# A change to a kernel

A Trainium2 kernel in raw Bass. Each change is traced through the code before it is run; then its result is given, and at the end why.

## The inputs

From the reference program:

~~~python
kernel_name = 'mk_xattn_ffn_d4_seqx_r8_f945d0'
~~~

The reference program's inputs, by name, type and shape:

~~~text
x: float32 [32, 128, 128]
ctx_768: float32 [32, 128, 96]
L0_xattn_Wv: float32 [64, 128]
L0_xattn_bv: float32 [64]
L0_xattn_Wt: float32 [64, 96]
L0_xattn_bt: float32 [64]
L0_ffn_router_w: float32 [8, 128]
L0_ffn_actor_w1: float32 [50, 128]
L0_ffn_actor_b1: float32 [50]
L0_ffn_actor_w2: float32 [6, 50]
L0_ffn_actor_b2: float32 [6]
L0_ffn_gate_w: float32 [8, 336, 128]
L0_ffn_up_w: float32 [8, 336, 128]
L0_ffn_down_w: float32 [8, 128, 336]
L1_xattn_Wq: float32 [128, 128]
L1_xattn_bq: float32 [128]
L1_xattn_Wk: float32 [96, 128]
L1_xattn_bk: float32 [128]
L1_xattn_Wv: float32 [96, 128]
L1_xattn_bv: float32 [128]
L1_ffn_Wr: float32 [128, 8]
L1_ffn_W1: float32 [8, 128, 512]
L1_ffn_W2: float32 [8, 512, 128]
L2_xattn_Wq: float32 [128, 128]
L2_xattn_bq: float32 [128]
L2_xattn_Wk: float32 [96, 128]
L2_xattn_bk: float32 [128]
L2_xattn_Wv: float32 [96, 128]
L2_xattn_bv: float32 [128]
L2_xattn_Wo: float32 [128, 128]
L2_xattn_bo: float32 [128]
L2_ffn_gate_W: float32 [8, 128]
L2_ffn_w1_e: float32 [8, 128, 512]
L2_ffn_w3_e: float32 [8, 128, 512]
L2_ffn_w2_e: float32 [8, 512, 128]
L2_ffn_w1_s: float32 [8, 128, 64]
L2_ffn_w3_s: float32 [8, 128, 64]
L2_ffn_w2_s: float32 [8, 64, 128]
L3_xattn_Wq: float32 [128, 128]
L3_xattn_bq: float32 [128]
L3_xattn_Wk: float32 [128, 96]
L3_xattn_bk: float32 [128]
L3_xattn_Wv: float32 [128, 96]
L3_xattn_bv: float32 [128]
L3_xattn_Wo: float32 [128, 128]
L3_xattn_bo: float32 [128]
L3_ffn_Wr: float32 [128, 8]
L3_ffn_br: float32 [8]
L3_ffn_W1: float32 [8, 128, 256]
L3_ffn_b1: float32 [8, 256]
L3_ffn_W2: float32 [8, 256, 128]
L3_ffn_b2: float32 [8, 128]
~~~

## The kernel

This version passes the check below. Parts that the changes do not touch are left out, as marked.

~~~python
from contextlib import ExitStack
import concourse.bass as bass
from concourse import mybir
ALU = mybir.AluOpType
ACT = mybir.ActivationFunctionType
AX = mybir.AxisListType
F32 = mybir.dt.float32
U32 = mybir.dt.uint32
P = 128
GROUPS = 8
T = 4
N = T * P
# ... lines 13 to 19 left out
LN_EPS, COS_EPS = 1e-5, 1e-8
# ... lines 21 to 34 left out
STEPS = GROUPS // 2
ROUNDS = [(1, 0), (1, 4), (2, 0), (2, 4), (3, 0), (3, 4)]
MAX_TILES = 40
LIST = STEPS * N
# ... lines 39 to 49 left out
ROUTED = [[(L, u, j) for j in range(MAX_TILES)] for u, (L, g0) in enumerate(ROUNDS)]
SHARED = [[(2, None, (g, t)) for g in range(g0, g0 + STEPS) for t in range(T)] for g0 in (0, 4)]
SEGMENTS = [ROUTED[0], ROUTED[1], SHARED[0], ROUTED[2], SHARED[1], ROUTED[3], ROUTED[4], ROUTED[5]]
TILES = [tile for segment in SEGMENTS for tile in segment]
FIRST = [sum(map(len, SEGMENTS[:k])) for k in range(len(SEGMENTS) + 1)]
ROUTED_NO = [sum(u is not None for _, u, _ in TILES[:n]) for n in range(len(TILES) + 1)]
GATED_NO = [sum(L == 2 for L, _, _ in TILES[:n]) for n in range(len(TILES) + 1)]
ROUND_END = [FIRST[k + 1] for k in (0, 1, 3, 5, 6, 7)]
# ... lines 58 to 64 stand in the diff
        self.per = [per] * units if isinstance(per, int) else list(per) + [0] * (units - len(per))
        self.base = [reps * sum(self.per[:L]) for L in range(units)]
    def at(self, layer, g, k):
        return g * self.per[layer] + (self.base[layer] + self.credit + k)
def build(nc, d, out):
    with ExitStack() as ctx:
# ... lines 71 to 74 left out
        def semaphore(name):
# ... lines 76 to 85 left out
        before = const[:, P + 4:P + 68].rearrange("p (e j) -> p e j", j=EXPERTS)
# ... lines 87 to 174 left out
        gate_back = sb("gate_back", [P, 2, T])
# ... lines 176 to 194 left out
        yg = ytmp
# ... lines 196 to 205 left out
        G, U, X = up[0:3]
# ... lines 207 to 223 left out
        proj_read = signal("proj_read", [4, 2, 2, 2])
        kv_read = signal("kv_read", [0, 1, 0, 0])
        kbd_done = signal("kbd_done", [0, 0, 1, 1])
# ... lines 227 to 234 left out
        xnT_done = norm_signals("xnT_done")
        x2T_done = signal("x2T_done", [1, 0, 1, 0])
# ... lines 237 to 251 left out
        aoT_done = signal("aoT_done", [0, 0, T, T])
        wo_done = signal("wo_done", [0, 0, 1, 1])
        bo_done = signal("bo_done", [0, 0, 1, 1])
        resid = signal("resid", 1)
        logits = signal("logits", 1)
        lg_done = signal("lg_done", 1)
# ... lines 258 to 278 left out
        rstep = signal("rstep", [0, 4, 4, 4])
# ... lines 280 to 282 left out
        gathered = [signal(f"gathered{s}", [0, 0, 16 * T, 16 * T, 16 * T]) for s in range(2)]
        cstep = signal("cstep", [0, 0, 1, 1, 1])
        combined = signal("combined", [0, 0, 1, 1, 1], 1)
        zeroed = semaphore("zeroed")
        xsT_psum, xsT_done = semaphore("xsT_psum"), semaphore("xsT_done")
        tile_g, tile_h = semaphore("tile_g"), semaphore("tile_h")
        tile_u, tile_t, tile_w = semaphore("tile_u"), semaphore("tile_t"), semaphore("tile_w")
# ... lines 290 to 295 left out
        def up_bank(L, i, which=0):
# ... lines 297 to 327 left out
        def around(S):
            n, r = divmod(S, PAIRS)
            group = lambda m: CHAIN[m] if 0 <= m < len(CHAIN) else None
            return group(n), group(n - 1), group(n + 1), r
# ... lines 332 to 341 left out
        def round_stored(eng, u):
            for r, stored in enumerate(y_stored):
                eng.wait_ge(stored, 16 * len(range(r, ROUTED_NO[ROUND_END[u]], RING)))
# ... lines 345 to 354 left out
        LN1, LN2 = 0, 1
        block = ctx.enter_context(nc.Block())
        @block.sync
        def _(sp):
# ... lines 359 to 417 left out
            def load_tile(n):
                L, u, j = TILES[n]
# ... lines 420 to 426 left out
            def load_weights(n):
                L, u, j = TILES[n]
# ... lines 429 to 482 left out
        def _(pe):
# ... lines 484 to 487 left out
            def transpose_norm(K, g, w):
                pe.wait_ge(xn_done[w].sem, xn_done[w].at(K, g, 1))
                rows, to = xn2 if K and w == LN2 else xn, D if K < 2 else X
                for t in range(T):
                    mm = pe.transpose(to[:, t * P:(t + 1) * P], rows[:, t, :], ident)
                mm.then_inc(xnT_psum[w].sem, 1)
# ... lines 494 to 507 left out
            def cosine_products(K, g):
                pe.wait_ge(proj_read.sem, proj_read.at(K, g, 4))
# ... lines 510 to 523 left out
            def scores1(g):
                pe.wait_ge(proj_read.sem, proj_read.at(1, g, 2))
# ... lines 526 to 540 left out
            def project_q(K, g):
                pe.wait_ge(xnT_done[LN1].sem, xnT_done[LN1].at(K, g, 1))
                pe.matmul(X[:, :], wq[:, K - 1, :], xnT[:, :], start=True, stop=True).then_inc(proj.sem, 1)
            def project_k(K, g):
                pe.wait_ge(proj_read.sem, proj_read.at(K, g, 1))
                pe.wait_ge(ctx2_loaded[g % 2], 16 * (CHAIN.index((K, g)) // 2 + 1))
                pe.matmul(X[:, :], wk[:, K - 1, :], ctxT2[:, g % 2, :], start=True, stop=True).then_inc(proj.sem, 1)
            def project_v(K, g):
                pe.wait_ge(kbd_done.sem, kbd_done.at(K, g, 1))
# ... lines 550 to 552 left out
            def scores(K, g, r):
                t = r // 2
                if r == 0:
                    pe.wait_ge(proj_read.sem, proj_read.at(K, g, 1))
                    pe.wait_ge(kbd_done.sem, kbd_done.at(K, g, 1))
# ... lines 558 to 564 left out
            def transpose_probs(K, g, r, i):
                q = 2 * r + i
                pe.wait_ge(exp_done.sem, exp_done.at(K, g, q + 1))
                pe.wait_ge(probT_done.sem, probT_done.at(K, g, q))
                for h in range(T):
                    mm = pe.transpose(B4[:, h, :], prob[:, q % 4, h, :], ident)
                mm.then_inc(probT_psum.sem, 1)
            def weigh_values(K, g, r):
                t = r // 2
                if r == 0:
                    pe.wait_ge(proj_read.sem, proj_read.at(K, g, 2))
                pe.wait_ge(probT_done.sem, probT_done.at(K, g, 2 * r + 2))
                if r % 2 == 0:
                    pe.wait_ge(ao_done.sem, ao_done.at(K, g, t))
                for i in range(2):
                    j = 2 * (r % 2) + i
                    cols = slice(32 * j, 32 * j + 32)
                    mm = pe.matmul(D[cols, :], va[:, g % 2, t, cols], probT[:, i, :, :].rearrange("p i q -> p (i q)"),
                                   start=True, stop=True)
                if r % 2:
                    mm.then_inc(av_done.sem, 1)
            def spread_sums(K, g, t):
                pe.wait_ge(rs_wide.sem, rs_wide.at(K, g, t + 1))
                pe.matmul(X[:, 0:P], rwide[:, t % 2, :], ident,
                          start=True, stop=True).then_inc(rs_psum.sem, 1)
            def project_out(K, g):
                pe.wait_ge(aoT_done.sem, aoT_done.at(K, g, T))
                for t in range(T):
                    mm = pe.matmul(X4[:, t, :], aoT[:, t * P:(t + 1) * P], wo[:, K - 2, :], start=True, stop=True)
                mm.then_inc(wo_done.sem, 1)
            def route(K, g):
                pe.wait_ge(xnT_done[LN2].sem, xnT_done[LN2].at(K, g, 1))
                if K == 2:
                    pe.wait_ge(x2T_done.sem, x2T_done.at(K, g, 1))
# ... lines 599 to 603 left out
            def places(K, g):
                pe.wait_ge(mask_done.sem, mask_done.at(K, g, 1))
                pe.sem_inc(alone, 1)
                to = D if K < 2 else X
                pe.matmul(to[:, 0:T * EXPERTS], earlier, mask[:, :, :].rearrange("p t e -> p (t e)"),
                          start=True, stop=True, skip_group_check=True)
                for t in range(T):
                    mm = pe.matmul(to[:, (t + 1) * EXPERTS:(T + 1) * EXPERTS].rearrange("p (u e) -> p u e", e=EXPERTS),
                                   ones[:, :], mask[:, t, :].unsqueeze(1).to_broadcast([P, T - t, EXPERTS]),
                                   start=False, stop=True, skip_group_check=True)
                mm.then_inc(place_psum.sem, 1)
# ... lines 615 to 648 left out
            def up_product(g, i):
                if i == 0:
                    pe.wait_ge(x2T_done.sem, x2T_done.at(0, g, 1))
# ... lines 652 to 676 left out
            def transpose_rows(n):
                r = ROUTED_NO[n]
                if n == 0 or TILES[n - 1][1] != TILES[n][1]:
# ... lines 680 to 685 left out
            def tile_up(n):
                L, u, j = TILES[n]
                w = weights_of(n)
                if u is None:
                    g, t = j
                    if t == 0:
                        pe.wait_ge(x2T_done.sem, x2T_done.at(2, g, 1))
                        pe.wait_ge(shared_loaded, 3 * 16)
                    rows = x2T[:, g % 4, t * P:(t + 1) * P]
                else:
                    r = ROUTED_NO[n]
                    pe.wait_ge(xsT_done, r + 1)
# ... lines 698 to 710 stand in the diff
                    mm.then_inc(tile_u, 1)
            def tile_down(n, turned):
                L, u, j = TILES[n]
                w = weights_of(n)
                pe.wait_ge(tile_h, n + 1)
                if n:
# ... lines 717 to 719 left out
                for c in range(HIDDEN[L] // P):
                    mm = pe.matmul(YT, hT[:, n % 2, c * P:(c + 1) * P],
                                   w[:, DOWN_AT[L] + c * P:DOWN_AT[L] + (c + 1) * P],
                                   start=(c == 0), stop=(c == HIDDEN[L] // P - 1))
                mm.then_inc(tile_y, 1)
            def tile_turns(turns):
                for down, rows, up_ in turns:
                    if down is not None:
                        tile_down(down, ROUTED_NO[down + DEPTH if rows is not None else
                                                  (up_ + 1 if up_ is not None else down + 1)])
                    if rows is not None and TILES[rows][1] is not None:
                        transpose_rows(rows)
                    if up_ is not None:
                        tile_up(up_)
            def step(g):
                if g < STEPS:
# ... lines 736 to 738 left out
                for turns, p in step_slots(g - STEPS):
                    tile_turns(turns)
                    pre(1, g, p)
            def slot(S):
                now, behind, ahead, r = around(S)
                last, _, _, rl = around(S - 1)
                first, second = slot_turns(S)
                if now:
# ... lines 747 to 807 stand in the diff
        @block.scalar
        def _(act):
            act.wait_ge(w_loaded, W0_DMAS)
            for K in (1, 2, 3):
                scale = float(P) ** -0.5 if K == 1 else float(HD) ** -0.5
                ins = act.activation(bqs[:, K - 1:K], bq[:, K - 1:K], ACT.Copy, scale=scale)
            ins.then_inc(started, 1)
            act.wait_ge(started, 2)
            def evacuate_norm(K, g, w):
                act.wait_ge(xnT_psum[w].sem, xnT_psum[w].at(K, g, 1))
                rows, out_ = (D, xnT) if K < 2 else (X, xnT2 if w == LN2 else xnT)
                act.activation(out_[:, :], rows[:, :], ACT.Copy).then_inc(xnT_done[w].sem, 1)
                if w == LN2 and K in (0, 2):
                    act.activation(x2T[:, g % 2 if K == 0 else g % 4, :], rows[:, :], ACT.Copy).then_inc(x2T_done.sem, 1)
            def read_projections(K, g):
                act.wait_ge(proj.sem, proj.at(K, g, 1))
                if K == 0:
                    act.activation(vT, D[0:HID0, :], ACT.Identity, bias=bv0[:, 0:1]).then_inc(proj_read.sem, 1)
                    act.activation(vsq, D[0:HID0, :], ACT.Square, bias=bv0[:, 0:1]).then_inc(proj_read.sem, 1)
                    act.wait_ge(proj.sem, proj.at(K, g, 2))
                    act.activation(tT, A[0:HID0, :], ACT.Copy).then_inc(proj_read.sem, 1)
                    act.activation(tsq, A[0:HID0, :], ACT.Square).then_inc(proj_read.sem, 1)
                    return
                act.activation(qT[:, 0, :], D[:, :], ACT.Identity, bias=bqs[:, K - 1:K], scale=float(P) ** -0.5)\
                    .then_inc(proj_read.sem, 1)
                act.wait_ge(proj.sem, proj.at(K, g, 2))
                act.activation(kT, A[:, :], ACT.Copy).then_inc(proj_read.sem, 1)
            def exponentials1(g):
                act.wait_ge(nmax_done.sem, nmax_done.at(1, g, 1))
                for t in range(T):
                    ins = act.activation(prob[:, 0, t, :], A4[:, t, :], ACT.Exp, bias=nmax[:, 0, t:t + 1],
                                         accum_out=sums[:, 0, t:t + 1])
                ins.then_inc(exp_done.sem, 1)
            def read_queries(K, g):
                act.wait_ge(proj.sem, proj.at(K, g, 1))
                act.activation(qT[:, g % 2, :], X[:, :], ACT.Identity, bias=bqs[:, K - 1:K], scale=float(HD) ** -0.5)\
                    .then_inc(proj_read.sem, 1)
            def spread_keys(K, g):
                act.wait_ge(proj.sem, proj.at(K, g, 2))
                for i in range(4):
                    ins = act.activation(kbd[:, g % 2, i, :], X[:, :], ACT.Copy, scale=head_mask[:, i:i + 1])
                ins.then_inc(kbd_done.sem, 1)
            def read_values(K, g):
                act.wait_ge(proj.sem, proj.at(K, g, 3))
                act.activation(va[:, g % 2, :, :], X4[:, :, :], ACT.Copy).then_inc(proj_read.sem, 1)
            def exponentials(K, g, r, i):
                q = 2 * r + i
                t, j = q // 4, q % 4
                act.wait_ge(nmax_done.sem, nmax_done.at(K, g, q + 1))
                for h in range(T):
                    ins = act.activation(prob[:, q % 4, h, :], scores_in[i][:, h, :], ACT.Exp, bias=nmax[:, i, h:h + 1],
                                         accum_out=sums[:, t % 2, T * j + h:T * j + h + 1])
                ins.then_inc(exp_done.sem, 1)
            def evacuate_probs(K, g, r, i):
                act.wait_ge(probT_psum.sem, probT_psum.at(K, g, 2 * r + i + 1))
                act.activation(probT[:, i, :, :], B4[:, :, :], ACT.Copy).then_inc(probT_done.sem, 1)
            def exp_logits(K, g):
                act.wait_ge(dl_done.sem, dl_done.at(K, g, 1))
                act.activation(ex[:, :, :], dl[:, :, :], ACT.Exp).then_inc(ex_done.sem, 1)
# ... lines 867 to 900 left out
            def tile_hidden(n):
                L = TILES[n][0]
                act.wait_ge(tile_g, n + 1)
                if L == 3:
                    for c in range(HIDDEN[L] // P):
                        ins = act.activation(hT[:, n % 2, c * P:(c + 1) * P], up_of(n)[:, c * P:(c + 1) * P], ACT.Relu,
                                             bias=weights_of(n)[:, B1_AT + c:B1_AT + c + 1])
                    ins.then_inc(tile_h, 1)
                elif L == 2:
                    act.activation(tg[:, n % 2, :], G[:, :], ACT.Tanh, scale=0.5).then_inc(tile_t, 1)
                else:
                    act.activation(hT[:, n % 2, :], up_of(n)[:, :], ACT.Relu).then_inc(tile_h, 1)
            def tile_turns(turns):
                for _, _, up_ in turns:
                    if up_ is not None:
                        tile_hidden(up_)
            def step(g):
                if g < STEPS:
                    for p in range(PRE_LEN[1]):
                        pre(1, g, p)
                    return
                for turns, p in step_slots(g - STEPS):
                    pre(1, g, p)
                    tile_turns(turns)
            def slot(S):
# ... lines 926 to 953 stand in the diff
        @block.vector
        def _(dve):
            dve.memset(ctxT2[C:C + 1, :, :], 1.0).then_inc(started, 1)
            dve.wait_ge(started, 2)
            dve.wait_ge(w_loaded, W0_DMAS)
# ... lines 959 to 961 left out
            def norm_moments(K, g, w):
                if w == LN1 and K == 1:
                    dve.wait_ge(x_added.sem, x_added.at(0, g, EXPERTS))
                if w == LN1 and K > 1:
                    dve.wait_ge(combined.sem, combined.at(K, g, 1))
                if w == LN2:
                    dve.wait_ge(resid.sem, resid.at(K, g, 1))
                dve.wait_ge(mom_done[w].sem, mom_done[w].at(K, g, 0))
                dve.sem_inc(alone, 1)
                for t in range(T):
                    ins = dve.bn_stats(stats[:, w, t, :], x[:, g, t, :])
                ins.then_inc(stats_done[w].sem, 1)
                dve.wait_ge(stats_done[w].sem, stats_done[w].at(K, g, 1))
                dve.sem_inc(alone, 1)
                for t in range(T):
                    ins = dve.bn_aggr(moments[:, w, t, :], stats[:, w, t, :])
                ins.then_inc(mom_done[w].sem, 1)
            def normalize(K, g, w):
                dve.wait_ge(rstd_done[w].sem, rstd_done[w].at(K, g, 1))
                rows = xn2 if K and w == LN2 else xn
                if K and w == LN2 and (K, g) != (1, 0):
                    dve.wait_ge(scattered.sem, scattered.at(K, g, 0))
                for t in range(T):
                    ins = dve.tensor_scalar(rows[:, t, :], x[:, g, t, :], moments[:, w, t, 0:1], rstd[:, w, t:t + 1],
                                            ALU.subtract, ALU.mult)
                ins.then_inc(xn_done[w].sem, 1)
            def cosine(K, g, p):
# ... lines 989 to 991 left out
                if p == 6:
                    dve.wait_ge(cos_psum.sem, cos_psum.at(K, g, 3))
                    for t in range(T):
                        ins = dve.tensor_scalar(rden[:, t, :], D4[:, t, :], norm[:, t:t + 1], 1.0 / COS_EPS,
                                                ALU.mult, ALU.min)
                    ins.then_inc(cos_dve.sem, 1)
                    dve.wait_ge(cos_dve.sem, cos_dve.at(K, g, 1))
                    dve.tensor_tensor(tmp[:, :, :], A4[:, :, :], rden, ALU.mult).then_inc(cos_dve.sem, 1)
                    dve.wait_ge(cos_dve.sem, cos_dve.at(K, g, 2))
                    dve.tensor_tensor(x[:, g, :, :], x[:, g, :, :], tmp[:, :, :], ALU.add).then_inc(resid.sem, 1)
# ... lines 1002 to 1014 left out
            def invert_sums(K, g, t):
                dve.wait_ge(exp_done.sem, exp_done.at(K, g, 4 * t + 4))
                dve.reciprocal(rsum[:, t % 2, :], sums[:, t % 2, :]).then_inc(rsum_done.sem, 1)
                dve.wait_ge(rsum_done.sem, rsum_done.at(K, g, t + 1))
                dve.tensor_copy(rwide[:, t % 2, :].rearrange("p (h d) -> p h d", d=HD),
                                rsum[:, t % 2, :].unsqueeze(2).to_broadcast([P, HEADS, HD])).then_inc(rs_wide.sem, 1)
            def pick_heads(K, g, t):
                dve.wait_ge(av_done.sem, av_done.at(K, g, t + 1))
                dve.tensor_tensor(ao[:, :, :], D4[:, :, :], head_mask.unsqueeze(2).to_broadcast([P, 4, P]),
                                  ALU.mult).then_inc(ao_done.sem, 1)
# ... lines 1025 to 1030 stand in the diff
            def add_attention(K, g):
                dve.wait_ge(wo_done.sem, wo_done.at(K, g, 1))
                dve.wait_ge(bo_done.sem, bo_done.at(K, g, 1))
                dve.tensor_tensor(x[:, g, :, :], x[:, g, :, :], X4[:, :, :], ALU.add).then_inc(resid.sem, 1)
            def add_attention1(K, g):
                dve.wait_ge(av_done.sem, av_done.at(K, g, 1))
                dve.reciprocal(rsum[:, 0, 0:T], sums[:, 0, 0:T]).then_inc(rsum_done.sem, 1)
                dve.wait_ge(rsum_done.sem, rsum_done.at(K, g, 1))
                dve.tensor_tensor(tmp[:, :, :], D4[:, :, :], rsum[:, 0, 0:T].unsqueeze(2).to_broadcast([P, T, P]),
                                  ALU.mult).then_inc(ao_done.sem, 1)
                dve.wait_ge(ao_done.sem, ao_done.at(K, g, 1))
                dve.tensor_tensor(x[:, g, :, :], x[:, g, :, :], tmp[:, :, :], ALU.add).then_inc(resid.sem, 1)
            def gate_start(K, g):
                dve.wait_ge(logits.sem, logits.at(K, g, 1))
                lgp = (B if K < 2 else X)[:, 0:T * EXPERTS].rearrange("p (t e) -> p t e", t=T)
                if K == 3:
                    dve.tensor_tensor(lg[:, :, :], lgp, br3[:, :].unsqueeze(1).to_broadcast([P, T, EXPERTS]),
                                      ALU.add).then_inc(lg_done.sem, 1)
                else:
                    dve.tensor_copy(lg[:, :, :], lgp).then_inc(lg_done.sem, 1)
                dve.wait_ge(lg_done.sem, lg_done.at(K, g, 1))
# ... lines 1052 to 1060 left out
            def find_k(K, g):
# ... lines 1062 to 1064 left out
                dve.scalar_tensor_tensor(out=al[:, :, :], in0=alp, scalar=0.5,
                                         in1=ab2[:, :].unsqueeze(1).to_broadcast(wide),
                                         op0=ALU.mult, op1=ALU.add).then_inc(gstep.sem, 1)
# ... lines 1068 to 1075 left out
                dve.scalar_tensor_tensor(out=al[:, :, :], in0=aeq[:, :, :], scalar=-64.0,
                                         in1=iota1.unsqueeze(1).to_broadcast(wide),
                                         op0=ALU.mult, op1=ALU.add).then_inc(gstep.sem, 1)
# ... lines 1079 to 1081 left out
                dve.scalar_tensor_tensor(out=wsel[:, :, :], in0=rank[:, :, :], scalar=-64.0,
                                         in1=kk[:, :].unsqueeze(2).to_broadcast([P, T, EXPERTS]),
                                         op0=ALU.add, op1=ALU.is_lt).then_inc(gstep.sem, 1)
            def gate_finish(K, g):
# ... lines 1086 to 1088 left out
                if K == 0:
                    dve.wait_ge(ex_done.sem, ex_done.at(K, g, 1))
                    dve.tensor_tensor(wsel[:, :, :], wsel[:, :, :], ex[:, :, :], ALU.mult).then_inc(gstep.sem, 1)
                else:
                    dve.wait_ge(ex_done.sem, ex_done.at(K, g, 1))
                    dve.scalar_tensor_tensor(out=wsel[:, :, :], in0=rank[:, :, :], scalar=2.0, in1=ex[:, :, :],
                                             op0=ALU.is_lt, op1=ALU.mult).then_inc(gstep.sem, 1)
# ... lines 1096 to 1101 left out
                dve.scalar_tensor_tensor(out=gstat[:, :, :] if K else gates[:, g % 2, :, :],
                                         in0=wsel[:, :, :], scalar=GATE_SCALE[K],
                                         in1=grec[:, :].unsqueeze(2).to_broadcast(wide),
                                         op0=ALU.mult, op1=ALU.mult).then_inc(gates_done.sem, 1)
            def rank_sum(K, g):
                dve.wait_ge(rank_pool.sem, rank_pool.at(K, g, 2))
                dve.tensor_reduce(rank[:, :, :].rearrange("p t e -> p (t e)"),
                                  gt[:, :, :, :].rearrange("p t e j -> p (t e) j"), AX.X, ALU.add)\
# ... lines 1110 to 1113 left out
            def find_rows(K, g):
                dve.wait_ge(place_psum.sem, place_psum.at(K, g, 1))
                wide, rows = [P, T, EXPERTS], D if K < 2 else X
                dve.tensor_tensor(place[:, :, :], rows[:, 0:T * EXPERTS].rearrange("p (t e) -> p t e", t=T),
                                  next_row[:, :].unsqueeze(1).to_broadcast(wide), ALU.add).then_inc(rstep.sem, 1)
                dve.wait_ge(rstep.sem, rstep.at(K, g, 1))
                dve.tensor_tensor(next_row[:, :], next_row[:, :], rows[:, T * EXPERTS:(T + 1) * EXPERTS], ALU.add)\
                    .then_inc(rstep.sem, 1)
                dve.wait_ge(gates_done.sem, gates_done.at(K, g, 1))
                for s in range(2):
                    dve.scalar_tensor_tensor(out=pick[:, s, :, :], in0=rank[:, :, :], scalar=float(s),
                                             in1=place[:, :, :], op0=ALU.is_equal, op1=ALU.mult)
                    ins = dve.scalar_tensor_tensor(out=pick[:, 2 + s, :, :], in0=rank[:, :, :], scalar=float(s),
                                                   in1=gstat[:, :, :], op0=ALU.is_equal, op1=ALU.mult)
                ins.then_inc(rstep.sem, 1)
                dve.wait_ge(rstep.sem, rstep.at(K, g, 3))
                dve.tensor_reduce(picked[:, :, :].rearrange("p s t -> p (s t)"),
                                  pick[:, :, :, :].rearrange("p s t e -> p (s t) e"), AX.X, ALU.add)\
                    .then_inc(rstep.sem, 1)
                dve.wait_ge(rstep.sem, rstep.at(K, g, 4))
                dve.tensor_copy(routes[:, g, :, :], picked[:, :, :])
                dve.tensor_copy(pos_now[:, :, :], picked[:, 0:2, :]).then_inc(pos_done.sem, 1)
            def recall(K, g):
# ... lines 1137 to 1152 stand in the diff
                    norm_moments(K, g, LN1)
                if p == 1:
                    normalize(K, g, LN1)
                if K == 0:
                    cosine(K, g, p)
                else:
# ... lines 1159 to 1165 left out
                if p == n:
                    norm_moments(K, g, LN2)
                if p == n + 1:
                    normalize(K, g, LN2)
                if p == n + 3:
                    gate_start(K, g)
                if p == n + 4:
                    rank_sum(K, g)
                    if K == 0:
                        dve.wait_ge(act_pool.sem, act_pool.at(K, g, 1))
                        dve.tensor_scalar(ay2, ay2, GELU_C, 1.0, ALU.mult, ALU.add).then_inc(act_dve.sem, 1)
                if K == 0 and p == n + 5:
                    dve.wait_ge(act1.sem, act1.at(K, g, 2))
                    dve.scalar_tensor_tensor(out=aa, in0=ath, scalar=1.0, in1=ay, op0=ALU.add, op1=ALU.mult)\
# ... lines 1180 to 1214 left out
            def make_table(u):
# ... lines 1216 to 1219 left out
                dve.wait_ge(pos_done.sem, pos_done.at(ROUNDS[u][0], ROUNDS[u][1] + STEPS - 1, 1))
# ... lines 1221 to 1225 left out
                dve.tensor_reduce(ntile[:, :], tcmp, AX.X, ALU.add).then_inc(tstep.sem, 1)
                after(3)
                dve.tensor_tensor(ncmp, ntile[:, :].unsqueeze(1).to_broadcast([P, EXPERTS, EXPERTS]),
                                  before, ALU.mult).then_inc(tstep.sem, 1)
                after(4)
                dve.tensor_reduce(tprev[:, :], ncmp, AX.X, ALU.add).then_inc(tstep.sem, 1)
                after(5)
                dve.tensor_tensor(tend[:, :], tprev[:, :], ntile[:, :], ALU.add).then_inc(tstep.sem, 1)
# ... lines 1234 to 1237 left out
                dve.tensor_tensor(jcmp2, jcmp, ntile[:, :].unsqueeze(1).to_broadcast(per_tile),
                                  ALU.mult).then_inc(tstep.sem, 1)
                after(8)
                dve.tensor_reduce(tile_e[:, :], jcmp, AX.X, ALU.add)
                dve.tensor_reduce(tile_o[:, :], jcmp2, AX.X, ALU.add).then_inc(tstep.sem, 1)
# ... lines 1243 to 1245 left out
                dve.scalar_tensor_tensor(out=tile_r[:, :], in0=tile_e[:, :], scalar=float(LIST // P),
                                         in1=tile_k[:, :], op0=ALU.mult, op1=ALU.add).then_inc(tstep.sem, 1)
# ... lines 1248 to 1252 left out
            def tile_result(n):
                L, u, j = TILES[n]
# ... lines 1255 to 1269 left out
            def tile_gated(n):
                k = GATED_NO[n] + 1
                dve.wait_ge(tile_t, k)
                dve.scalar_tensor_tensor(out=tg[:, n % 2, :], in0=tg[:, n % 2, :], scalar=1.0, in1=G[:, :],
                                         op0=ALU.add, op1=ALU.mult).then_inc(tile_w, 1)
                dve.wait_ge(tile_w, k)
                dve.wait_ge(tile_u, k)
                dve.tensor_tensor(hT[:, n % 2, :], tg[:, n % 2, :], U[:, :], ALU.mult).then_inc(tile_h, 1)
            def tile_turns(turns):
                for down, rows, up_ in turns:
                    if rows is not None and TILES[rows][1] is not None:
                        r = ROUTED_NO[rows]
                        dve.wait_ge(xsT_psum, r + 1)
                        dve.tensor_copy(xsT[:, r % 2, :], XT).then_inc(xsT_done, 1)
                    if down is not None:
                        tile_result(down)
                    if up_ is not None and TILES[up_][0] == 2:
                        tile_gated(up_)
            def step(g):
                if g == STEPS:
                    make_table(0)
                if g < STEPS:
                    for p in range(PRE_LEN[1]):
                        pre(1, g, p)
                    return
                for turns, p in step_slots(g - STEPS):
                    tile_turns(turns)
                    pre(1, g, p)
            def slot(S):
                now, behind, ahead, r = around(S)
# ... lines 1300 to 1338 stand in the diff
                        make_table(ROUNDS.index((K, g - STEPS + 1)))
            def end():
                turns = turns_of(7)
# ... lines 1342 to 1348 stand in the diff
            pool.memset(ones[:, :], 1.0)
            pool.memset(half[:, 0:8], -0.5)
            pool.memset(half[:, 8:16], 0.5)
            pool.memset(eps[:, :], LN_EPS).then_inc(consts, 1)
            pool.memset(gt[:, :, :, :], 0.0).then_inc(consts, 1)
            pool.memset(zeros, 0.0).then_inc(consts, 1)
# ... lines 1355 to 1358 left out
            def inverse_deviation(K, g, w):
                pool.wait_ge(mom_done[w].sem, mom_done[w].at(K, g, 1))
                pool.tensor_tensor(vare[:, w, :], moments[:, w, :, 1], eps[:, :], ALU.add).then_inc(vare_done[w].sem, 1)
                pool.wait_ge(vare_done[w].sem, vare_done[w].at(K, g, 1))
                pool.tensor_tensor(rstd[:, w, :], vare[:, w, :], half[:, 0:T], ALU.pow).then_inc(rstd_done[w].sem, 1)
            def norms(K, g):
# ... lines 1365 to 1367 left out
                pool.tensor_tensor(diag, ident.unsqueeze(1).to_broadcast([P, T, P]),
                                   norm[:, T:2 * T].unsqueeze(2).to_broadcast([P, T, P]), ALU.mult)\
                    .then_inc(norm_pool.sem, 1)
            def count_before(K, g):
                full = [P, T, EXPERTS, EXPERTS]
                pool.wait_ge(compared.sem, compared.at(K, g, 1))
                pool.tensor_tensor(eq[:, :, :, :], eq[:, :, :, :], before.unsqueeze(1).to_broadcast(full),
                                   ALU.mult).then_inc(rank_pool.sem, 1)
# ... lines 1376 to 1387 left out
            def gather(K, g):
                pool.wait_ge(recalled.sem, recalled.at(K, g, 1))
                pool.sem_inc(alone, 1)
                for s in range(2):
                    for t in range(T):
                        pool.indirect_dma_start(
                            out=yg[:, s, t, :], in_=list_from(K, g)[:, :], out_offset=None,
                            in_offset=bass.IndirectOffsetOnAxis(ap=pos_back[:, s, t:t + 1], axis=0))\
                            .then_inc(gathered[s].sem, 16)
            def pre(K, g, p):
# ... lines 1398 to 1406 left out
                if K == 0 and p == n + 4:
                    pool.wait_ge(act1.sem, act1.at(K, g, 1))
                    pool.tensor_tensor(ay2, ay, ay, ALU.mult).then_inc(act_pool.sem, 1)
                    pool.wait_ge(act_dve.sem, act_dve.at(K, g, 1))
                    pool.tensor_tensor(ay2, ay2, ay, ALU.mult).then_inc(act_pool.sem, 1)
            def add_bias(K, g):
                pool.wait_ge(xn_done[LN1].sem, xn_done[LN1].at(K, g, 1))
# ... lines 1414 to 1417 left out
            def hidden(g, i):
# ... lines 1419 to 1422 left out
                pool.tensor_tensor(hid[0:rows, i % HRING, :], tg[0:rows, i % 2, :], uc[0:rows, i % 2, :],
                                   ALU.mult).then_inc(hid_ready.sem, 1)
            def add_expert(g, e):
# ... lines 1426 to 1428 left out
                pool.tensor_tensor(x[:, g, :, :], x[:, g, :, :], ytmp[:, e % 2, :, :], ALU.add)\
# ... lines 1430 to 1444 left out
                        add_expert(g, done_before(0, i))
                add_expert(g, EXPERTS - 1)
            def step(g):
                for p in range(PRE_LEN[1]):
                    pre(1, g, p)
                    if p == NORM2[1] + 7:
# ... lines 1451 to 1467 stand in the diff
            def end():
                for g in range(GROUPS):
                    if g % STEPS == 0:
                        round_stored(pool, 4 + g // STEPS)
                    gather(4, g)
# ... lines 1473 to 1480 left out
    before = np.broadcast_to(np.tril(np.ones((EXPERTS, EXPERTS), np.float32), -1).reshape(1, 64), (P, 64))
# ... lines 1482 to 1528 left out
~~~

## The check

Each version is built for the chip and then run in the instruction-level simulator with its race detector on. The run must end, and the outputs must be finite and agree with the reference within bounds. A version can fail by a data race, a semaphore race, a deadlock, NaN or inf, wrong values, a read of memory that it has not written, or a refusal by the build. The simulator fills memory that was never written with NaN and refuses most reads of bytes that still belong to an earlier tile. The race detector takes semaphore waits and drains, with what follows from them, as order. Queue order serves between TensorE's matmuls and transposes, except in the row-tile case below; on another engine it does not order a compute instruction's write after an earlier compute instruction's read, whatever the distance. It also counts as data races, when nothing orders them, two engines on one PSUM bank and 32-partition quadrant, reads included; two matmuls from different row tiles of one tiling mode into one bank and quadrant; and two Pool instructions in which different Q7 cores both read or both write the same 16 partitions, the cores being counted from each operand's start partition. A wait on an engine's compute instruction covers its earlier compute instructions. Most reads of SBUF or PSUM bytes last written under another tensor's name are refused, padding included.

## Change 1, to the kernel above

~~~diff
--- before.py
+++ after.py
@@ -58,7 +58,7 @@
 PAIRS = QUADS // 2
 CHAIN = [(K, g) for K in (2, 3) for g in range(GROUPS)]
 SPAN = {1: (-6, 24), 2: (24, 42), 3: (42, 56), 4: (57, 74), 5: (74, 88), 6: (105, 136)}
-SLOTS = range(-9, PAIRS * len(CHAIN) + PAIRS)
+SLOTS = range(-10, PAIRS * len(CHAIN) + PAIRS)
 class Signal:
     def __init__(self, sem, per, credit=0, units=LAYERS + 1, reps=GROUPS):
         self.sem, self.credit = sem, credit
@@ -698,13 +698,16 @@
                     pe.wait_ge(wt_loaded[r % WRING], 16 * (r // WRING + 1))
                     rows = xsT[:, r % 2, :]
                 both = L == 2 or n and TILES[n - 1][0] == 2
-                if n > (not both):
+                if L == 2 and TILES[n - 1][0] == 2:
+                    pe.wait_ge(tile_w, GATED_NO[n])
+                elif n > (not both):
                     pe.wait_ge(tile_h, n if both else n - 1)
                 bank_g = up_of(n)
                 for c in range(HIDDEN[L] // P):
                     mm = pe.matmul(bank_g[:, c * P:(c + 1) * P], w[:, c * P:(c + 1) * P], rows, start=True, stop=True)
                 mm.then_inc(tile_g, 1)
                 if L == 2:
+                    pe.wait_ge(tile_h, n)
                     for c in range(HIDDEN[L] // P):
                         mm = pe.matmul(U[:, c * P:(c + 1) * P], w[:, HIDDEN[L] + c * P:HIDDEN[L] + (c + 1) * P], rows,
                                        start=True, stop=True)
@@ -747,61 +750,68 @@
                     scores(*now, r)
                 if last:
                     transpose_probs(*last, rl, 0)
+                if r == 1 and behind:
+                    spread_sums(*behind, 3)
+                if r == 3 and now:
+                    if behind:
+                        pe.wait_ge(resid.sem, resid.at(*behind, 1))
+                    spread_sums(*now, 0)
+                if r == 4 and behind:
+                    if ahead:
+                        pe.wait_ge(xnT_done[LN1].sem, xnT_done[LN1].at(*ahead, 1))
+                    elif now:
+                        pe.wait_ge(aoT_done.sem, aoT_done.at(*now, 1))
+                    transpose_norm(*behind, LN2)
+                if r == 6 and behind:
+                    if ahead:
+                        pe.wait_ge(kbd_done.sem, kbd_done.at(*ahead, 1))
+                    elif now:
+                        pe.wait_ge(aoT_done.sem, aoT_done.at(*now, 2))
+                    places(*behind)
+                tile_turns(first)
+                if last:
+                    transpose_probs(*last, rl, 1)
+                if r == 4 and ahead:
+                    if behind:
+                        pe.wait_ge(xnT_done[LN2].sem, xnT_done[LN2].at(*behind, 1))
+                        if behind[0] == 2:
+                            pe.wait_ge(x2T_done.sem, x2T_done.at(*behind, 1))
+                    elif now:
+                        pe.wait_ge(aoT_done.sem, aoT_done.at(*now, 1))
+                    project_q(*ahead)
+                if r == 5 and now:
+                    if behind:
+                        pe.wait_ge(lg_done.sem, lg_done.at(*behind, 1))
+                    elif ahead:
+                        pe.wait_ge(proj_read.sem, proj_read.at(*ahead, 1))
+                    spread_sums(*now, 1)
+                if r == 7 and now:
+                    if ahead:
+                        pe.wait_ge(proj_read.sem, proj_read.at(*ahead, 2))
+                    elif behind:
+                        pe.wait_ge(rstep.sem, rstep.at(*behind, 2))
+                    spread_sums(*now, 2)
+                tile_turns(second)
+                if last:
+                    weigh_values(*last, rl)
+                if r == 1 and behind:
+                    project_out(*behind)
                 if r == 3 and ahead:
                     if now:
                         pe.wait_ge(aoT_done.sem, aoT_done.at(*now, 1))
                     transpose_norm(*ahead, LN1)
                 if r == 4 and behind:
+                    if ahead:
+                        pe.wait_ge(proj_read.sem, proj_read.at(*ahead, 1))
                     route(*behind)
                 if r == 5 and ahead:
                     if now:
                         pe.wait_ge(aoT_done.sem, aoT_done.at(*now, 2))
                     project_k(*ahead)
-                tile_turns(first)
-                if last:
-                    transpose_probs(*last, rl, 1)
-                if r == 1 and behind:
-                    project_out(*behind)
-                if r == 3 and behind:
-                    if ahead:
-                        pe.wait_ge(xnT_done[LN1].sem, xnT_done[LN1].at(*ahead, 1))
-                    elif now:
-                        pe.wait_ge(aoT_done.sem, aoT_done.at(*now, 1))
-                    transpose_norm(*behind, LN2)
-                if r == 4 and ahead:
-                    if behind:
-                        pe.wait_ge(lg_done.sem, lg_done.at(*behind, 1))
-                    project_q(*ahead)
-                if r == 5 and behind:
-                    if ahead:
-                        pe.wait_ge(kbd_done.sem, kbd_done.at(*ahead, 1))
-                    elif now:
-                        pe.wait_ge(aoT_done.sem, aoT_done.at(*now, 2))
-                    places(*behind)
                 if r == 6 and ahead:
                     if behind:
                         pe.wait_ge(rstep.sem, rstep.at(*behind, 2))
                     project_v(*ahead)
-                tile_turns(second)
-                if last:
-                    weigh_values(*last, rl)
-                if last and rl % 2:
-                    t = rl // 2
-                    if r == 2 and behind:
-                        pe.wait_ge(resid.sem, resid.at(*behind, 1))
-                    if r == 4:
-                        if ahead:
-                            pe.wait_ge(proj_read.sem, proj_read.at(*ahead, 1))
-                        elif behind:
-                            pe.wait_ge(lg_done.sem, lg_done.at(*behind, 1))
-                    if r == 6:
-                        if ahead:
-                            pe.wait_ge(proj_read.sem, proj_read.at(*ahead, 2))
-                        elif behind:
-                            pe.wait_ge(rstep.sem, rstep.at(*behind, 2))
-                    if r == 0:
-                        pe.wait_ge(aoT_done.sem, aoT_done.at(*last, 3))
-                    spread_sums(*last, t)
             def end():
                 tile_turns(turns_of(7))
             run(lambda: first_group(pe, pre), trip, step, slot, end, pe)
@@ -926,28 +936,31 @@
                 now, behind, ahead, r = around(S)
                 last, _, _, rl = around(S - 1)
                 first, second = slot_turns(S)
+                if r == 0 and around(S - 1)[2]:
+                    read_values(*around(S - 1)[2])
+                if r == 6 and ahead:
+                    spread_keys(*ahead)
                 if last:
                     evacuate_probs(*last, rl, 0)
                 if now:
                     exponentials(*now, r, 0)
+                if not first and last:
+                    evacuate_probs(*last, rl, 1)
+                if r == 4 and behind:
+                    evacuate_norm(*behind, LN2)
+                tile_turns(first[:1])
+                if now:
+                    exponentials(*now, r, 1)
+                tile_turns(first[1:])
+                if first and last:
+                    evacuate_probs(*last, rl, 1)
+                if r == 4 and ahead:
+                    read_queries(*ahead)
+                tile_turns(second)
+                if r == 5 and behind:
+                    exp_logits(*behind)
                 if r == 3 and ahead:
                     evacuate_norm(*ahead, LN1)
-                if r == 5 and ahead:
-                    spread_keys(*ahead)
-                if now:
-                    exponentials(*now, r, 1)
-                tile_turns(first)
-                if last:
-                    evacuate_probs(*last, rl, 1)
-                if r == 3 and behind:
-                    evacuate_norm(*behind, LN2)
-                if r == 4 and ahead:
-                    read_queries(*ahead)
-                if r == 4 and behind:
-                    exp_logits(*behind)
-                if r == 6 and ahead:
-                    read_values(*ahead)
-                tile_turns(second)
             def end():
                 tile_turns(turns_of(7))
             run(lambda: first_group(act, pre), trip, step, slot, end, act)
@@ -1025,6 +1038,7 @@
                 dve.wait_ge(ao_done.sem, ao_done.at(K, g, t + 1))
                 dve.tensor_reduce(ao_sum[:, :], ao[:, :, :].rearrange("p i q -> p q i"), AX.X, ALU.add)\
                     .then_inc(ao_summed.sem, 1)
+            def divide_heads(K, g, t):
                 dve.wait_ge(ao_summed.sem, ao_summed.at(K, g, t + 1))
                 dve.wait_ge(rs_psum.sem, rs_psum.at(K, g, t + 1))
                 dve.tensor_tensor(aoT[:, t * P:(t + 1) * P], ao_sum[:, :], X[:, 0:P], ALU.mult).then_inc(aoT_done.sem, 1)
@@ -1137,16 +1151,15 @@
                 dve.wait_ge(combined.sem, combined.at(K, g, 0))
                 dve.tensor_copy(gate_back[:, :, :], routes[:, g, 2:4, :])
                 dve.tensor_copy(pos_back[:, :, :], routes[:, g, 0:2, :]).then_inc(recalled.sem, 1)
-            def combine(K, g):
-                for s in range(2):
-                    dve.wait_ge(gathered[s].sem, gathered[s].at(K, g, 16 * T))
-                    if s:
-                        dve.wait_ge(cstep.sem, cstep.at(K, g, 1))
-                    for t in range(T):
-                        ins = dve.scalar_tensor_tensor(out=x[:, g, t, :], in0=yg[:, s, t, :],
-                                                       scalar=gate_back[:, s, t:t + 1], in1=x[:, g, t, :],
-                                                       op0=ALU.mult, op1=ALU.add)
-                    ins.then_inc((combined if s else cstep).sem, 1)
+            def combine(K, g, s):
+                dve.wait_ge(gathered[s].sem, gathered[s].at(K, g, 16 * T))
+                if s:
+                    dve.wait_ge(cstep.sem, cstep.at(K, g, 1))
+                for t in range(T):
+                    ins = dve.scalar_tensor_tensor(out=x[:, g, t, :], in0=yg[:, s, t, :],
+                                                   scalar=gate_back[:, s, t:t + 1], in1=x[:, g, t, :],
+                                                   op0=ALU.mult, op1=ALU.add)
+                ins.then_inc((combined if s else cstep).sem, 1)
             def pre(K, g, p):
                 n = NORM2[K]
                 if p == 0:
@@ -1300,39 +1313,43 @@
                 last, _, _, rl = around(S - 1)
                 before_last, _, _, rb = around(S - 2)
                 first, second = slot_turns(S)
-                if before_last and rb % 2:
-                    pick_heads(*before_last, rb // 2)
-                if last and rl % 2:
-                    invert_sums(*last, rl // 2)
-                if r == 3 and behind:
-                    normalize(*behind, LN2)
-                if r == 6 and behind:
-                    find_rows(*behind)
                 if now:
                     score_max(*now, r, 0)
                     score_max(*now, r, 1)
+                if last and rl % 2:
+                    invert_sums(*last, rl // 2)
+                if r == 5 and behind:
+                    gate_start(*behind)
+                if before_last and rb % 2:
+                    pick_heads(*before_last, rb // 2)
+                tile_turns(first)
+                if before_last and rb % 2:
+                    divide_heads(*before_last, rb // 2)
+                if r == 1 and ahead:
+                    combine(*ahead, 0)
+                if r == 2 and ahead:
+                    norm_moments(*ahead, LN1)
+                if r == 3 and ahead:
+                    normalize(*ahead, LN1)
+                if r == 6 and behind:
+                    find_rows(*behind)
+                tile_turns(second)
+                if r == 1 and ahead:
+                    combine(*ahead, 1)
+                if r == 2 and behind:
+                    add_attention(*behind)
+                    norm_moments(*behind, LN2)
+                if r == 3 and behind:
+                    normalize(*behind, LN2)
                 if r == 5 and behind:
                     rank_sum(*behind)
-                tile_turns(first)
-                if r == 1 and behind:
-                    add_attention(*behind)
-                if r == 2 and behind:
-                    norm_moments(*behind, LN2)
-                if r == 2 and ahead:
-                    combine(*ahead)
-                    norm_moments(*ahead, LN1)
-                if r == 4 and behind:
-                    gate_start(*behind)
-                if r == 5 and behind:
                     gate_finish(*behind)
-                tile_turns(second)
-                if r == 2 and ahead:
-                    normalize(*ahead, LN1)
-                if r == 7:
+                if r == 6:
                     later = around(S + 2 * PAIRS)[0]
                     if later:
                         recall(*later)
-                    if S == SLOTS[0]:
+                if r == 7:
+                    if S == SLOTS[1]:
                         make_table(1)
                     elif around(S - PAIRS)[0] and around(S - PAIRS)[0][1] % STEPS == STEPS - 1:
                         K, g = around(S - PAIRS)[0]
@@ -1342,7 +1359,8 @@
                 for g in range(GROUPS):
                     tile_turns(turns[11 * g:11 * (g + 1)])
                     recall(4, g)
-                    combine(4, g)
+                    combine(4, g, 0)
+                    combine(4, g, 1)
             run(lambda: first_group(dve, pre), trip, step, slot, end, dve)
         @block.gpsimd
         def _(pool):
@@ -1451,17 +1469,18 @@
                         scatter(1, g)
             def slot(S):
                 now, behind, ahead, r = around(S)
-                if r == 0 and ahead:
-                    if ahead[1] % STEPS == 0:
-                        round_stored(pool, 2 * (ahead[0] - 2) + ahead[1] // STEPS)
-                    gather(*ahead)
+                coming = around(S + PAIRS)[2]
+                if r == 7 and coming:
+                    if coming[1] % STEPS == 0:
+                        round_stored(pool, 2 * (coming[0] - 2) + coming[1] // STEPS)
+                    gather(*coming)
+                if r == 2 and ahead:
+                    inverse_deviation(*ahead, LN1)
                 if r == 2 and behind:
                     inverse_deviation(*behind, LN2)
-                if r == 2 and ahead:
-                    inverse_deviation(*ahead, LN1)
-                if r == 4 and behind:
+                if r == 5 and behind:
                     count_before(*behind)
-                if r == 4 and ahead:
+                if r == 5 and ahead:
                     add_bias(*ahead)
                 if r == 6 and behind:
                     scatter(*behind)
~~~

### Trace

Step 1. Hunks in order.
- `SLOTS` starts at -10 instead of -9.
- `tile_up`: for back-to-back L == 2 tiles the G bank waits on `tile_w`; the U products gain `tile_h >= n`.
- PE `slot`: `spread_sums`, norm transposes, `places`, `project_*`, `route` move between slots; all use bank X, with re-placed waits.
- ACT `slot`: `read_values` moves from r == 6 to r == 0 of the next group; `spread_keys` to r == 6; norms, exponentials and turns are reordered.
- DVE: `pick_heads` splits, adding `divide_heads`; `combine` splits by `s`; `slot` is reordered; `recall` moves to r == 6; `make_table(1)` is tied to `SLOTS[1]`; `end` calls `combine` twice.
- Pool `slot`: `gather` moves to r == 7 for `coming`; `inverse_deviation`, `count_before`, `add_bias` shift.

Step 2. `SLOTS`. `transpose_probs` and `exponentials` use q = 2r + i, and `exponentials` t = q // 4 with T = 4, so there are 16 quads and PAIRS is 8. S = -10 gives divmod = (-2, 6). There `recall` takes around(6)[0] = CHAIN[0]. S = -9 gives r = 7: `make_table(1)` fires at SLOTS[1], and `coming` = around(-1)[2] = CHAIN[0], so the gather follows the recall. Every later group gets its recall at r == 6 and its gather at r == 7 in the same manner. The extra slot is what the moved recall needs.

Step 3. `tile_up`. Is G overwritten while still read? For an L == 2 tile n after an L == 2 tile, `tile_w >= GATED_NO[n]` covers the `scalar_tensor_tensor` of tile n-1, which follows the Tanh read of G through `tile_t`. U is read by the last multiply of tile n-1, which raises `tile_h` to n, and PE waits `tile_h >= n` before U. Is `tg[:, n % 2, :]` safe? ACT writes it after `tile_g` n+1; PE had waited for tile n-1's `tile_w`, which on DVE stands behind tile n-2's final read. A wait covers earlier DVE instructions, so both buffers hold.

Step 4. Bank X, r = 1 to 3. `spread_sums(*behind, 3)` at r = 1 overwrites X, last read by `divide_heads` of t = 2 at r = 7. Its wait `rs_wide.at(K, g, 4)` comes from `invert_sums` t = 3 on DVE at r = 0, after that divide. `project_out` waits for `aoT_done` 4, the t = 3 divide at r = 1. `spread_sums(*now, 0)` at r = 3 waits `resid` of behind, raised by `add_attention` at r = 2. `transpose_norm(*ahead, LN1)` waits `aoT_done` 1 of now. Ordered.

Step 5. Bank X, r = 4 to 6. `transpose_norm(*behind, LN2)` waits for ahead's `xnT_done[LN1]`; ACT raises it at the end of r = 3. `project_q` waits for behind's LN2 evacuations, which ACT does before `first[:1]`. `route` waits `proj_read` 1, from `read_queries` ahead of ACT's second turns, while PE's `project_q` is also ahead of its second turns, so no cycle. At r = 5 `spread_sums(*now, 1)` waits `lg_done`; DVE runs `gate_start` early at r = 5. `project_k` waits `aoT_done` 2. At r = 6 `places` waits `kbd_done`; ACT runs `spread_keys` first thing at r = 6. `project_v` waits `rstep` 2 from `find_rows`, on DVE before its second turns, and stands at the end of PE's slot. All of these close.

Step 6. Bank X at r = 7. PE:
`if r == 7 and now: if ahead: pe.wait_ge(proj_read.sem, proj_read.at(*ahead, 2))`, then `spread_sums(*now, 2)`, then `tile_turns(second)`.
`proj_read` has two increments per K >= 2 group: `read_queries` and `read_values`. The second for ahead comes only from ACT's
`if r == 0 and around(S - 1)[2]: read_values(*around(S - 1)[2])`, the slot after this one.
Can ACT reach it while PE waits? In slot 7 ACT runs `evacuate_probs`, `exponentials`, `tile_turns(first)`: PE issues their producers (scores, both `transpose_probs`, first turns) before the wait. Then ACT runs `tile_turns(second)`, which calls `tile_hidden(up_)` with `act.wait_ge(tile_g, n + 1)`. That `tile_g` is raised by `tile_up(n)` in PE's `tile_turns(second)`, behind the PE wait. ACT processes its stream in order, so whenever `second` holds an `up_` at r = 7, this is a ring: PE waits for `read_values`, ACT for `tile_g`.

Step 7. Is `second` ever non-empty with an up at r = 7 while now and ahead exist? The body of `slot_turns` is left out. The printed counts: SPAN 3 is slots 42 to 56, and segment 3 is ROUTED[2] with 40 tiles, about three turns per slot. Slot 47 = 5*8 + 7 lies inside: now = CHAIN[5], ahead = CHAIN[6]. SPAN 5, 74 to 88, holds 40 tiles and the slots 79 and 87. Segment 1 has 40 tiles over 30 slots, covering slots 7, 15 and 23. With about three turns per slot, divided in `first` and `second`, an empty `second` at every one of these would need a special rule for r = 7, and no printed line suggests one. The replaced code read values at r == 6 before ACT's second turns, with its `spread_sums` wait after PE's second turns, so the ring is new.

Step 8. DVE joins the stall: `divide_heads` of t = 2 (rb = 5, so r = 7) waits `rs_psum`, which PE has not raised, ahead of its own `tile_turns(second)`. No engine can release another there.

Step 9. Remaining places. `combine(*ahead, 0)` and `combine(*ahead, 1)` at r = 1 keep the `cstep` order, and `norm_moments` LN1 at r = 2 waits `combined`. `yg` is refilled by the r = 7 gather only after `recalled`, itself behind `combined`. `rank_sum` and `count_before` meet at r = 5. `exp_logits` at r = 5 comes after ACT's second turns, and DVE's `gate_finish` comes after its own second turns. `divide_heads` has operands as before: SBUF and one PSUM input. No earlier data fault is seen.

Step 10. Weighing. Buffer reuse on X, G, U and `yg` appears guarded. The strongest fault is the r = 7 ring: PE's wait for `read_values` before the second turns, ACT's `read_values` after them. It does not depend on timing, only on `second` being populated in some r = 7 slot, which the tile counts make nearly sure. The forecast is a hang, with the hidden `slot_turns` the one reservation.

Verdict before the run: it deadlocks (chance of passing: 10 in 100).

### Result

The version deadlocked.

~~~text
DeadlockException: Deadlock detected!
simulate(): machine quiescent with 26 timeline(s) still parked — deadlock:
  core 0 I-15163: parked on SemWait { wait: SyncWait { sync_type: semaphore, id: 113, ant_name: Some("proj_read"), wait_mode: sem_ge_imm, wait_value: Some(52), wait_reg: None }, receive_overhead_ns: 12 }
  core 0 I-23493: parked on SemWait { wait: SyncWait { sync_type: semaphore, id: 187, ant_name: Some("tile_g"), wait_mode: sem_ge_imm, wait_value: Some(60), wait_reg: None }, receive_overhead_ns: 8 }
  core 0 I-28311: parked on SemWait { wait: SyncWait { sync_type: semaphore, id: 143, ant_name: Some("rs_psum"), wait_mode: sem_ge_imm, wait_value: Some(3), wait_reg: None }, receive_overhead_ns: 7 }
[cut]
~~~

## Trying a fix

Step 6 found this ring, at S = 7. `proj_read` 52 is 48 + 2·1 + 2: PE waits for `read_values(2, 1)`. ACT parks at `tile_g` 60 (tile 59), DVE at `rs_psum` 3. `read_values` must precede ACT's second turns at r = 7. The message is cut.

~~~diff
--- before.py
+++ after.py
@@ -937,6 +937,6 @@
                 last, _, _, rl = around(S - 1)
                 first, second = slot_turns(S)
-                if r == 0 and around(S - 1)[2]:
-                    read_values(*around(S - 1)[2])
+                if r == 7 and ahead:
+                    read_values(*ahead)
                 if r == 6 and ahead:
                     spread_keys(*ahead)
~~~

`project_v` ends PE's slot 6, and its `kbd_done` and `rstep` producers precede the second turns there. ACT can therefore read the values first in slot 7, before PE's wait for them. Each group is still read once, and `va` keeps two buffers. The risk is a later fault hidden by the stall, likely in left-out turns: the combine at r = 1 needs a round's stores before DVE's second turns. Chance of passing: 77 in 100.

The patched version passed the check.

The pass confirms that reading the values ahead of ACT's second turns breaks the ring; the patched version was not run on a chip. It cures the fault and gives up only the change's deferral of `read_values` to r == 0 of the next slot. The cause's "must precede ACT's second turns" holds only while PE's wait stands ahead of PE's second turns. Moving that wait behind them is another place to mend. This was not run. The forecast's likely later fault, a guess at left-out turns, did not show.

## Why change 1 failed

The rule comes from the code and the message: a wait may not stand ahead of work of its own engine that the engine raising the awaited event must see finished first. In the original passing kernel `read_values` preceded ACT's second turns at r == 6, and PE's wait for it followed PE's second turns. A chip would likely hang too (not run): the Trainium skill's page on hangs names unsatisfiable semaphore waits as a cause.

The trace in hindsight. The forecast was right. Step 6 decided it, and step 8 named the DVE wait that the message prints. Step 7 is partly false: "With about three turns per slot" fits segments 3 and 5 (40 tiles in 14 slots, about 2.9), but not segment 1, with 40 tiles in 30 slots, about 1.3. The hang came there, at tile 59 (segment 1 holds tiles 40 to 79). Step 7 also rested on the left-out `slot_turns`; the message settles that doubt, since ACT is parked on a tile whose `tile_up` PE had not completed. Step 1 is wrong where it says that the LN1 norm transpose, `project_*` and `route` move between slots: they keep their values of r, and what changes is their place within the slot, their waits or both. The patched version leaves PE's order as the change set it.

To carry over. When a cross-engine read is moved later, or a wait for it earlier, list what the reading engine must finish first, and check that no wait for that read stands on another engine ahead of the work that feeds those steps.
